# A change to a kernel

A Trainium2 kernel in raw Bass. Each change is traced through the code before it is run; then its result is given, and at the end why.

## The kernel

This version passes the check below. Parts that the changes do not touch are left out, as marked.

~~~python
from contextlib import ExitStack
import numpy as np
import concourse.bass as bass
from concourse import mybir
F32 = mybir.dt.float32
I32 = mybir.dt.int32
BF16 = mybir.dt.bfloat16
ALU = mybir.AluOpType
ACT = mybir.ActivationFunctionType
AX_X = mybir.AxisListType.X
RMAX = bass.bass_isa.ReduceOp.max
RADD = bass.bass_isa.ReduceOp.add
B, T, D = 8, 256, 128
TOK = B * T
P = 128
CHUNK = 512
NCHUNK = TOK // CHUNK
def high(ap):
    dims = "abcd"[:ap.ndim - 1]
    return ap.bitcast(BF16).rearrange(f"{' '.join(dims)} (n two) -> {' '.join(dims)} two n", two=2)[
        tuple(slice(None) for _ in dims) + (1,)]
STAGE_SEMAPHORES = []
class Memory:
    def __init__(self, nc, stack, tag):
        self.nc, self.stack, self.tag = nc, stack, tag
    def sb(self, name, shape, dt=F32):
        return self.stack.enter_context(self.nc.sbuf_tensor(f"{self.tag}_{name}", shape, dt))
    def ps(self, name, shape, dt=F32):
        return self.stack.enter_context(self.nc.psum_tensor(f"{self.tag}_{name}", shape, dt))
    def sem(self, name):
        sem = self.nc.alloc_semaphore(f"{self.tag}_{name}")
        if self.tag != "main":
            STAGE_SEMAPHORES.append(sem)
        return sem
# ... lines 35 to 37 left out
        def _(pool):
            nc.clear_and_free_semaphores(list(STAGE_SEMAPHORES))
            STAGE_SEMAPHORES.clear()
STEPS_IN_BODY = 4
def lstm_stage(nc, tag, src, dst, wx, wh, bias, h0, ident):
    with ExitStack() as stack:
        mem = Memory(nc, stack, tag)
        xw = mem.sb("xw", [P, T * 4 * B])
        gates = mem.sb("gates", [P, 4 * B])
        both = mem.sb("both", [P, 2 * B])
        half_bias = mem.sb("half_bias", [P, 4])
        w_scaled = mem.sb("w_scaled", [P, 4 * P])
        h_ring = mem.sb("h_ring", [P, STEPS_IN_BODY, B])
        h_rest, h_low = mem.sb("h_rest", [P, B]), mem.sb("h_low", [P, B], BF16)
        w_part = [mem.sb(f"w_part{n}", [P, 4 * P], BF16) for n in range(3)]
        w_rest = mem.sb("w_rest", [P, 4 * P])
        pre = mem.ps("pre", [P, 4, CHUNK])
        acc = mem.ps("acc", [P, 2, CHUNK])
        acc_o = mem.ps("acc_o", [P, 2, CHUNK])
        out_gate = mem.sb("out_gate", [P, B])
        o_psum = mem.sem("o_psum")
        cand_cell, state, tanh_c = gates[:, 2 * B:4 * B], gates[:, 3 * B:4 * B], pre[:, 3, 0:B]
        xw_psum, xw_act, xw_dve = mem.sem("xw_psum"), mem.sem("xw_act"), mem.sem("xw_dve")
        w_split = mem.sem("w_split")
        gates_psum, gates_ready = mem.sem("gates_psum"), mem.sem("gates_ready")
        mul_ready, cell_ready, tanh_ready = mem.sem("mul_ready"), mem.sem("cell_ready"), mem.sem("tanh_ready")
        h_ready, rest_ready, low_ready = mem.sem("h_ready"), mem.sem("rest_ready"), mem.sem("low_ready")
        table_ready, h_saved, bias_ready = mem.sem("table_ready"), mem.sem("h_saved"), mem.sem("bias_ready")
        FIRST, LAST = (0, 1, 3), (2,)
# ... lines 67 to 69 left out
        U = STEPS_IN_BODY
# ... lines 71 to 133 left out
                def split(u, s):
                    h = h_ring[:, u, :]
                    dve.wait_ge(h_ready, s)
                    nc.vector.tensor_tensor(h_rest[:, :], h, high(h), ALU.subtract).then_inc(rest_ready, 1)
                    dve.wait_ge(rest_ready, s)
                    nc.vector.tensor_tensor(h_low[:, :], h_rest[:, :], high(h_rest[:, :]), ALU.subtract).then_inc(low_ready, 1)
# ... lines 140 to 188 left out
SLOTS = 2 * TC
KN_EPS = 1e-6
BH = B // 2
# ... lines 192 to 196 left out
def recurrent_stages(nc, tag, x, y, wx, wh, bias, w_in, w_tok, w_q, beta_bias, w_out, sel_v, mask_r, mask_k, mask_q, mask_l, gate_sel,
                     r_wx, r_wh, r_bias, h0, ident, ident_bf):
    with ExitStack() as stack:
        mem = Memory(nc, stack, tag)
        cand_cell, tanh_c = mem.sb("cand_cell", [P, 2 * B]), mem.sb("tanh_c", [P, B])
        h_ring = mem.sb("h_ring", [P, SLOTS, B])
        h_rest, h_mid, h_low = mem.sb("h_rest", [P, B]), mem.sb("h_mid", [P, B], BF16), mem.sb("h_low", [P, B], BF16)
        w_part = [mem.sb(f"w_part{n}", [P, 4 * P], BF16) for n in range(3)]
        w_rest = mem.sb("w_rest", [P, 4 * P])
# ... lines 206 to 211 left out
        ssq, norm, inv = mem.sb("ssq", [P, HEADS2]), mem.sb("norm", [P, HEADS2]), mem.sb("inv", [P, HEADS2])
# ... lines 213 to 221 left out
        state, beta_s, pre = (mem.sb(n, [P, 4 * P]) for n in ("state", "beta_s", "pre"))
# ... lines 223 to 230 left out
        y_b, x_b = y.rearrange("p (b t) -> p b t", t=T), x.rearrange("p (b t) -> p b t", t=T)
# ... lines 232 to 254 left out
        def steps(wave, lo=0, hi=TC):
            return slice(wave * TC + lo, wave * TC + hi)
        BODIES = NTC + 4
        LSTM_PIECES = {0: (0,), 3: (1,), 4: (2,), 5: (3,)}, {1: (0, 1), 2: (2,), 4: (3,)}
# ... lines 259 to 609 left out
                nc.gpsimd.tensor_copy(w_part[0][:, :], wh).then_inc(s["w_split"], 1)
                pool.wait_ge(s["w_split"], 1)
                nc.gpsimd.tensor_tensor(w_rest[:, :], wh, w_part[0][:, :], ALU.subtract).then_inc(s["w_split"], 1)
                pool.wait_ge(s["w_split"], 2)
                nc.gpsimd.tensor_copy(w_part[1][:, :], w_rest[:, :]).then_inc(s["w_split"], 1)
                pool.wait_ge(s["w_split"], 3)
                nc.gpsimd.tensor_tensor(w_part[2][:, :], w_rest[:, :], w_part[1][:, :], ALU.subtract).then_inc(s["w_split"], 1)
# ... lines 617 to 647 left out
                    nc.vector.tensor_tensor(h_rest[:, :], h, high(h), ALU.subtract).then_inc(s["rest_ready"], 1)
                    dve.wait_ge(s["rest_ready"], n + 2)
                    nc.vector.tensor_tensor(h_low[:, :], h_rest[:, :], high(h_rest[:, :]), ALU.subtract).then_inc(s["low_ready"], 1)
# ... lines 651 to 662 left out
                    nc.vector.tensor_tensor(h_low[:, :], rest, h_mid[:, :], ALU.subtract).then_inc(s["low_ready"], 1)
# ... lines 664 to 735 left out
                nc.vector.tensor_copy(h_ring[:, SLOTS - 1, :], h0).then_inc(s["h_ready"], 1)
# ... lines 737 to 867 left out
NHEAD, HD = 16, 8
QUAD = 32
NQUAD = 4
RUNS = NHEAD // NQUAD
HALF = T // 2
SPAN = HALF + T
# ... lines 874 to 876 left out
    scale = float(HD) ** -0.5
# ... lines 878 to 880 left out
        mem = Memory(nc, stack, tag)
# ... lines 882 to 891 left out
        prob = mem.sb("prob", [P, 2, NQUAD, SPAN])
# ... lines 893 to 941 left out
                    nc.tensor.matmul(m_ps[:, 0:T], wo, heads_t[:, :], start=True, stop=True).then_inc(s["out_psum"], 1)
# ... lines 943 to 1144 left out
                    nc.vector.tensor_tensor(x[:, here(n)], m_ps[:, 0:T], x[:, here(n)], ALU.add).then_inc(s["x_added"], 1)
# ... lines 1146 to 1177 left out
        mem = Memory(nc, stack, tag)
        ps = mem.ps("ps", [P, 2, B])
        z, sig, h, gate = (mem.sb(n, [P, B]) for n in ("z", "sig", "h", "gate"))
        z_psum, sig_ready, z_ready, h_ready = (mem.sem(n) for n in ("z_psum", "sig_ready", "z_ready", "h_ready"))
        gate_psum, gate_ready, factor_ready, done = (mem.sem(n) for n in ("gate_psum", "gate_ready", "factor_ready", "done"))
        with nc.Block() as block:
            @block.tensor
            def _(pe):
                nc.tensor.matmul(ps[:, 0, :], w1, cond, start=True, stop=True).then_inc(z_psum, 1)
                pe.wait_ge(h_ready, 1)
                nc.tensor.matmul(ps[:, 1, :], w2, h[:, :], start=True, stop=True).then_inc(gate_psum, 1)
            @block.scalar
            def _(act):
                act.wait_ge(z_psum, 1)
                nc.scalar.activation(sig[:, :], ps[:, 0, :], ACT.Sigmoid, bias=b1).then_inc(sig_ready, 1)
                act.wait_ge(gate_psum, 1)
                nc.scalar.activation(gate[:, :], ps[:, 1, :], ACT.Sigmoid, bias=b2).then_inc(gate_ready, 1)
            @block.vector
            def _(dve):
                dve.wait_ge(sig_ready, 1)
                nc.vector.tensor_scalar(z[:, :], ps[:, 0, :], b1, None, ALU.add).then_inc(z_ready, 1)
                dve.wait_ge(z_ready, 1)
                nc.vector.tensor_tensor(h[:, :], z[:, :], sig[:, :], ALU.mult).then_inc(h_ready, 1)
                dve.wait_ge(gate_ready, 1)
                nc.vector.tensor_scalar(sig[:, :], gate[:, :], 1.0, None, ALU.add).then_inc(factor_ready, 1)
                dve.wait_ge(factor_ready, 1)
                nc.vector.tensor_tensor(dst.rearrange("p (b t) -> p b t", t=T), x.rearrange("p (b t) -> p b t", t=T),
                                        sig[:, :].unsqueeze(2).broadcast_to([P, B, T]), ALU.mult).then_inc(done, 1)
# ... lines 1206 to 1208 left out
    both = np.stack([cols, np.concatenate([cols[..., half:], cols[..., :half]], -1)], 1)
# ... lines 1210 to 1224 left out
NEXP = 8
TILES = CHUNK // P
FAR = 3.0e38
MAGIC = 1.5 * 2.0 ** 23
def over_experts(ap):
    return ap.unsqueeze(2).broadcast_to([P, TILES, NEXP])
def over_tiles(ap):
    return ap.unsqueeze(1).broadcast_to([P, TILES, NEXP])
def top2(nc, dve, score, rank, buf, one, picked, chain, at):
    best, buf2 = one
# ... lines 1235 to 1245 left out
        last = nc.vector.tensor_tensor(hit, buf, over_experts(best), ALU.is_equal)
# ... lines 1247 to 1257 left out
def expert_stage(nc, tag, src, x, router, w_gate, b_gate, w_up, b_up, w_down, b_down, rank, ident):
    glu = w_up is not None
    with ExitStack() as stack:
        mem = Memory(nc, stack, tag)
        y = mem.sb("y", [P, CHUNK])
        small = {n: mem.sb(n, [P, TILES, NEXP]) for n in ("prob", "buf", "buf2", "picked", "share", "score")}
        best, norm = mem.sb("best", [P, TILES]), mem.sb("norm", [P, TILES])
        prob, buf, buf2, picked, share, score = (small[n][:, :, :] for n in small)
        share_t = mem.sb("share_t", [NEXP, CHUNK])
        sig, part = mem.sb("sig", [P, 2, CHUNK]), mem.sb("part", [P, 2, CHUNK])
        hidden = mem.sb("hidden", [P, 2, 2, CHUNK])
        acc = mem.sb("acc", [P, TILES, P])
        h_ps = mem.ps("h_ps", [P, 4, CHUNK])
        out_ps = mem.ps("out_ps", [P, 2, TILES, P])
        log_ps, turn_ps = mem.ps("log_ps", [P, CHUNK]), mem.ps("turn_ps", [P, CHUNK])
        logits = log_ps[:, 0:TILES * NEXP].rearrange("p (a e) -> p a e", e=NEXP)
# ... lines 1274 to 1278 left out
        with nc.Block() as block:
            @block.gpsimd
            def _(pool):
                pool.sem_inc(s["log_psum"], 1)
                with pool.Fori(0, NCHUNK) as c:
                    pool.wait_ge(s["log_psum"], c + 1)
                    nc.gpsimd.tensor_copy(y[:, :], src[:, bass.ds(c * CHUNK, CHUNK)]).then_inc(s["y_ready"], 1)
            @block.tensor
            def _(pe):
                def first_layer(c, e):
                    here = src[:, bass.ds(c * CHUNK, CHUNK)]
                    for n in range(2):
                        unit = 2 * NEXP * c + 2 * e + n
# ... lines 1292 to 1302 left out
                def second_layer(c, e):
                    pe.wait_ge(s["h_ready"], 2 * NEXP * c + 2 * e + (4 if glu else 2))
                    if e >= 2:
                        pe.wait_ge(s["acc_ready"], TILES * (NEXP * c + e - 1))
                    for a in range(TILES):
                        for n in range(2):
                            last = nc.tensor.matmul(out_ps[:, e % 2, a, :], hidden[:, e % 2, n, a * P:(a + 1) * P],
                                                    w_down[:, e, n, :], start=(n == 0), stop=(n == 1))
                    last.then_inc(s["out_psum"], 1)
# ... lines 1312 to 1340 left out
            def _(act):
                with act.Fori(0, NCHUNK) as c:
                    act.wait_ge(s["exp_in"], c + 1)
                    nc.scalar.activation(prob, score, ACT.Exp).then_inc(s["exp_ready"], 1)
                    for e in range(NEXP):
                        for n in range(2):
                            unit = 2 * NEXP * c + 2 * e + n
                            act.wait_ge(s["h_psum"], unit + 1)
                            if glu:
                                nc.scalar.activation(sig[:, n, :], h_ps[:, 2 * n, :], ACT.Sigmoid,
                                                     bias=b_gate[:, e, n:n + 1]).then_inc(s["sig_ready"], 1)
                            else:
                                if e >= 2:
                                    act.wait_ge(s["out_psum"], NEXP * c + e - 1)
                                nc.scalar.activation(hidden[:, e % 2, n, :], h_ps[:, 2 * (e % 2) + n, :], ACT.Relu,
                                                     bias=b_gate[:, e, n:n + 1]).then_inc(s["h_ready"], 1)
            @block.vector
            def _(dve):
                dve.sem_inc(s["x_added"], 1)
                if glu:
                    dve.sem_inc(s["h_ready"], 2)
                chain = s["chain"]
                def route(c):
# ... lines 1364 to 1367 left out
                    nc.vector.tensor_tensor(score, logits, over_experts(best[:, :]), ALU.subtract).then_inc(s["exp_in"], 1)
# ... lines 1369 to 1380 left out
                    if glu:
                        nc.vector.tensor_tensor(buf, prob, picked, ALU.mult).then_inc(chain, 1)
                        dve.wait_ge(chain, at + 1)
                        nc.vector.tensor_reduce(norm[:, :], buf, AX_X, ALU.add).then_inc(chain, 1)
                        dve.wait_ge(chain, at + 2)
                        nc.vector.tensor_scalar(norm[:, :], norm[:, :], 1e-9, None, ALU.add).then_inc(chain, 1)
                        dve.wait_ge(chain, at + 3)
                        nc.vector.reciprocal(best[:, :], norm[:, :]).then_inc(chain, 1)
                        dve.wait_ge(chain, at + 4)
                        nc.vector.tensor_tensor(share, buf, over_experts(best[:, :]), ALU.mult).then_inc(s["share_ready"], 1)
                        nc.vector.sem_inc(chain, 1)
                    else:
                        nc.vector.tensor_tensor(share, prob, picked, ALU.mult).then_inc(s["share_ready"], 1)
                        nc.vector.sem_inc(chain, 1)
                def turned_shares(c):
                    dve.wait_ge(s["share_psum"], c + 1)
                    nc.vector.tensor_copy(share_t[:, :], turn_ps[0:NEXP, :]).then_inc(s["share_t_ready"], 1)
                def output_biases(c):
                    dve.wait_ge(s["bias_psum"], c + 1)
                    nc.vector.tensor_copy(acc[:, :, :].rearrange("p a d -> p (a d)"), log_ps[:, :]).then_inc(s["bias_ready"], 1)
                def hidden_layer(c, e):
                    for n in range(2):
                        unit = 2 * NEXP * c + 2 * e + n
                        dve.wait_ge(s["sig_ready"], unit + 1)
                        nc.vector.scalar_tensor_tensor(part[:, n, :], h_ps[:, 2 * n, :], b_gate[:, e, n:n + 1],
                                                       sig[:, n, :], ALU.add, ALU.mult).then_inc(s["part_ready"], 1)
                        dve.wait_ge(s["part_ready"], unit + 1)
                        if e >= 2:
                            dve.wait_ge(s["out_psum"], NEXP * c + e - 1)
                        nc.vector.scalar_tensor_tensor(hidden[:, e % 2, n, :], h_ps[:, 2 * n + 1, :],
                                                       b_up[:, e, n:n + 1], part[:, n, :], ALU.add,
                                                       ALU.mult).then_inc(s["h_ready"], 1)
                def add_expert(c, e):
                    dve.wait_ge(s["out_psum"], NEXP * c + e + 1)
                    if e == 0:
                        dve.wait_ge(s["bias_ready"], c + 1)
                    else:
                        dve.wait_ge(s["acc_ready"], TILES * (NEXP * c + e))
                    for a in range(TILES):
                        nc.vector.scalar_tensor_tensor(acc[:, a, :], out_ps[:, e % 2, a, :], share[:, a, e:e + 1],
                                                       acc[:, a, :], ALU.mult, ALU.add).then_inc(s["acc_ready"], 1)
                with dve.Fori(0, NCHUNK) as c:
                    route(c)
                    if glu:
                        hidden_layer(c, 0)
                    turned_shares(c)
                    if glu:
                        hidden_layer(c, 1)
                    output_biases(c)
                    for e in range(NEXP):
                        if glu and 1 <= e < NEXP - 1:
                            hidden_layer(c, e + 1)
                        add_expert(c, e)
# ... lines 1434 to 1439 stand in the diff
        cond_w = mem.sb("cond_w", [P, B, NEXP])
        t_bias = mem.sb("t_bias", [P, B, NEXP])
        y = mem.sb("y", [P, CHUNK])
        small = {n: mem.sb(n, [P, TILES, NEXP]) for n in ("prob", "buf", "buf2", "picked", "share", "score")}
        prob, buf, buf2, picked, share, score = (small[n][:, :, :] for n in small)
        best, norm, have, even = (mem.sb(n, [P, TILES]) for n in ("best", "norm", "have", "even"))
        sig, part = mem.sb("sig", [P, 2, CHUNK]), mem.sb("part", [P, 2, CHUNK])
        shared = mem.sb("shared", [P, 2, CHUNK])
        routed = mem.sb("routed", [P, NEXP // 2, CHUNK])
        acc = mem.sb("acc", [P, TILES, P])
        h_ps = mem.ps("h_ps", [P, 4, CHUNK])
        out_ps = mem.ps("out_ps", [P, 2, TILES, P])
        log_ps, turn_ps = mem.ps("log_ps", [P, CHUNK]), mem.ps("turn_ps", [P, CHUNK])
        logits = log_ps[:, 0:TILES * NEXP].rearrange("p (a e) -> p a e", e=NEXP)
        names = ("cond_w_ready", "t_psum", "t_bias_ready", "y_ready", "log_psum", "chain", "score_in", "prob_ready",
                 "s_psum", "sig_ready", "part_ready", "shared_ready", "r_psum", "routed_ready", "out_psum", "acc_ready",
                 "turn_psum", "dst_ready")
        s = {n: mem.sem(n) for n in names}
        ROUTE = TOP2_OPS + 9
        with nc.Block() as block:
            @block.gpsimd
            def _(pool):
                pool.sem_inc(s["log_psum"], 1)
                with pool.Fori(0, NCHUNK) as c:
                    pool.wait_ge(s["log_psum"], c + 1)
                    nc.gpsimd.tensor_copy(y[:, :], src[:, bass.ds(c * CHUNK, CHUNK)]).then_inc(s["y_ready"], 1)
            @block.tensor
            def _(pe):
# ... lines 1468 to 1470 left out
                with pe.Fori(0, NCHUNK) as c:
                    here = src[:, bass.ds(c * CHUNK, CHUNK)]
# ... lines 1473 to 1475 left out
                    last.then_inc(s["log_psum"], 1)
# ... lines 1477 to 1488 left out
                    last.then_inc(s["out_psum"], 1)
# ... lines 1490 to 1504 left out
            def _(act):
                with act.Fori(0, NCHUNK) as c:
# ... lines 1507 to 1515 left out
                    nc.scalar.activation(dst[:, bass.ds(c * CHUNK, CHUNK)], turn_ps[:, :], ACT.Identity,
                                         scale=1.0 / 3.0).then_inc(s["dst_ready"], 1)
            @block.vector
            def _(dve):
# ... lines 1520 to 1527 left out
                def route(c):
# ... lines 1529 to 1568 left out
                    nc.vector.tensor_copy(acc[:, :, :], out_ps[:, 0, :, :]).then_inc(s["acc_ready"], TILES)
# ... lines 1570 to 1578 left out
        mem = Memory(nc, stack, tag)
# ... lines 1580 to 1587 left out
        ps = mem.ps("ps", [P, NCHUNK, CHUNK])
        sizes_ready, all_ready, chain = mem.sem("sizes_ready"), mem.sem("all_ready"), mem.sem("chain")
# ... lines 1590 to 1592 left out
            def _(pool):
                pool.wait_ge(sizes_ready, 2)
                nc.gpsimd.partition_all_reduce(most_all[:, :], most[:, :], P, RMAX).then_inc(all_ready, 1)
                nc.gpsimd.partition_all_reduce(size_all[:, :], size[:, :], P, RADD).then_inc(all_ready, 1)
# ... lines 1597 to 1626 left out
            def _(pe):
                pe.wait_ge(chain, 10)
                for c in range(NCHUNK):
                    nc.tensor.matmul(ps[:, c, :], wq[:, :], xq[:, c * CHUNK:(c + 1) * CHUNK],
                                     start=True, stop=True).then_inc(out_psum, 1)
# ... lines 1632 to 1868 left out
            def _(act):
                nc.scalar.activation(size[:, :, :], xb, ACT.Abs).then_inc(size_ready, 1)
                act.wait_ge(p_ready, 1)
                nc.scalar.activation(p[:, :, :], p[:, :, :], ACT.Exp, scale=2.0).then_inc(exp_ready, 1)
# ... lines 1873 to 1920 left out
            def _(pe):
                with pe.Fori(0, B // 2) as i:
                    for u in range(2):
                        b = i * 2 + u
                        here = x[:, bass.ds(b * T, T)]
                        pe.wait_ge(z_ready, b + 1)
                        nc.tensor.matmul(z_ps[:, u, 0:T], v_all, here, start=True, stop=True).then_inc(z_psum, 1)
                        pe.wait_ge(dst_ready, b + 1)
                        nc.tensor.matmul(y_ps[:, u, 0:T], w, here, start=True, stop=False)
                        pe.wait_ge(z_ready, b + 3)
                        nc.tensor.matmul(y_ps[:, u, 0:T], u_all, z[:, u, :], start=False, stop=True).then_inc(y_psum, 1)
            @block.vector
            def _(dve):
                nc.vector.tensor_scalar(bias[:, :], cond, fc_bias, None, ALU.add).then_inc(bias_ready, 1)
                dve.sem_inc(z_ready, 2)
                dve.sem_inc(y_psum, 2)
                with dve.Fori(0, B // 2) as i:
                    for u in range(2):
                        b = i * 2 + u
                        dve.wait_ge(z_psum, b + 1)
                        dve.wait_ge(y_psum, b + 1)
                        nc.vector.tensor_scalar(z[:, u, :], z_ps[:, u, 0:T], pick[:, bass.ds(b, 1)], None,
                                                ALU.mult).then_inc(z_ready, 1)
            @block.scalar
            def _(act):
                act.sem_inc(dst_ready, 2)
                act.wait_ge(bias_ready, 1)
                with act.Fori(0, B // 2) as i:
                    for u in range(2):
                        b = i * 2 + u
                        act.wait_ge(y_psum, b + 3)
                        nc.scalar.activation(dst[:, bass.ds(b * T, T)], y_ps[:, u, 0:T], ACT.Gelu,
                                             bias=bias[:, bass.ds(b, 1)]).then_inc(dst_ready, 1)
# ... lines 1954 to 2235 left out
def packs(i):
# ... lines 2237 to 2242 left out
    base = {
# ... lines 2244 to 2248 left out
        "rank": np.tile(np.arange(NEXP, 0, -1, dtype=np.float32), (P, 1)),
# ... lines 2250 to 2278 left out
    l3 = {
# ... lines 2280 to 2292 left out
def packed(pack):
    total = sum(int(np.prod(a.shape[1:])) for a in pack.values())
    whole = np.zeros((P, total), np.float32)
# ... lines 2296 to 2302 left out
def views(buffer, places):
    letters = "abc"
    out = {}
    for name, (at, shape) in places.items():
        part = buffer[0:shape[0], at:at + int(np.prod(shape[1:]))]
        if len(shape) > 2:
            dims = letters[:len(shape) - 1]
            part = part.rearrange(f"p ({' '.join(dims)}) -> p {' '.join(dims)}", **dict(zip(dims, shape[1:])))
        out[name] = part
    return out
def program(nc, dram, out, places, first=0, last=8):
    STAGE_SEMAPHORES.clear()
    with ExitStack() as stack:
# ... lines 2316 to 2327 left out
        l1, l3 = views(odd_buf, places["l1"]), views(odd_buf, places["l3"])
        run_mask = base["run_mask"]
        ident, ones, rank, cond = base["ident"], base["ones"], base["rank"], base["cond"]
# ... lines 2331 to 2336 left out
                def _(pool):
                    if STAGE_SEMAPHORES:
                        nc.clear_and_free_semaphores(list(STAGE_SEMAPHORES))
                        STAGE_SEMAPHORES.clear()
                @block.sync
                def _(sp):
                    for dst, src, name in load:
                        sp.dma_start(dst, src).then_inc(loaded[name], 16)
                    if need:
                        sp.wait_ge(loaded[need[0]], 16 * need[1])
# ... lines 2347 to 2350 left out
            def _(dve):
                nc.vector.tensor_copy(ident_bf, ident)
                nc.vector.tensor_copy(mask_bf, base["mask"])
                nc.vector.tensor_copy(mask_t_bf, base["mask_t"])
# ... lines 2355 to 2366 left out
        if first <= 3 < last:
            routed_cond_stage(nc, "l1r", x, y, cond, l1["r_w"], l1["r_t"], l1["r_b"], l1["sw1"], l1["sw3"], l1["sw2"],
                              l1["rw1"], l1["rw2"], rank, ones, ident)
            expert_stage(nc, "l1f", y, x, l1["f_r"], l1["f_w1"], l1["f_b1"], None, None, l1["f_w2"], l1["f_b2"], rank, ident)
        between([(odd_buf[:, 0:widths["l3"]], dram["l3"], "l3")], ("l2", 1))
        if first <= 4 < last:
            recurrent_stages(nc, "l2r", x, y, l2["wx"], l2["wh"], l2["b"], l2["w_in"], l2["w_tok"], l2["w_q"],
                             l2["beta_bias"], l2["w_out"], l2["sel_v"], l2["mask_r"], l2["mask_k"], l2["mask_q"],
                             l2["mask_l"], l2["gate_sel"], l2["r_wx"], l2["r_wh"], l2["r_b"], cond, ident, ident_bf)
        decay_buf = mem.sb("decay", [P, RUNS, NQUAD, T + HALF])
        decay = decay_buf[:, :, :, :]
        between([(decay, dram["decay"], "decay")])
        if first <= 5 < last:
            bit_ffn_stage(nc, "l2f", y, x, l2["f_w"], ident, ident_bf)
        between((), ("l3", 1))
        between((), ("decay", 1))
        if first <= 6 < last:
# ... lines 2384 to 2392 stand in the diff
                sp.dma_start(out, x).then_inc(stored, 16)
                sp.wait_ge(stored, 16)
def host_arrays(inputs):
    i = {name: np.asarray(a) for name, a in inputs.items()}
    layers, decay = packs(i)
    arrays, places = {"x": np.ascontiguousarray(i["x"].transpose(2, 0, 1).reshape(D, TOK))}, {}
    for name, pack in layers.items():
        arrays[name], places[name] = packed(pack)
    arrays["decay"] = np.ascontiguousarray(decay)
    return arrays, places
def kernel(**inputs):
# ... lines 2404 to 2413 left out
~~~

## The check

Each version is built for the chip and then run in the instruction-level simulator with its race detector on. The run must end, and the outputs must be finite and agree with the reference within bounds. A version can fail by a data race, a semaphore race, a deadlock, NaN or inf, wrong values, a read of memory that it has not written, or a refusal by the build. The simulator fills memory that was never written with NaN and refuses most reads of bytes that still belong to an earlier tile. The race detector takes semaphore waits and drains, with what follows from them, as order. Queue order serves between TensorE's matmuls and transposes, except in the row-tile case below; on another engine it does not order a compute instruction's write after an earlier compute instruction's read, whatever the distance. It also counts as data races, when nothing orders them, two engines on one PSUM bank and 32-partition quadrant, reads included; two matmuls from different row tiles of one tiling mode into one bank and quadrant; and two Pool instructions in which different Q7 cores both read or both write the same 16 partitions, the cores being counted from each operand's start partition. A wait on an engine's compute instruction covers its earlier compute instructions. Most reads of SBUF or PSUM bytes last written under another tensor's name are refused, padding included.

## Change 1, to the kernel above

~~~diff
--- before.py
+++ after.py
@@ -1434,6 +1434,358 @@
                     dve.wait_ge(s["turn_psum"], c + 1)
                     here = x[:, bass.ds(c * CHUNK, CHUNK)]
                     nc.vector.tensor_tensor(here, turn_ps[:, :], here, ALU.add).then_inc(s["x_added"], 1)
+LW = 16
+LWAVES = T // LW
+IFG = 3 * LW * B
+def lstm_expert_stage(nc, tag, x, hs, wx, wh, bias, h0, router, w_gate, b_gate, w_up, b_up, w_down, b_down, rank, ident):
+    with ExitStack() as stack:
+        mem = Memory(nc, stack, tag)
+        gates, both = mem.sb("gates", [P, 4 * B]), mem.sb("both", [P, 2 * B])
+        state, tanh_c, out_gate = gates[:, 3 * B:4 * B], mem.sb("tanh_c", [P, B]), mem.sb("out_gate", [P, B])
+        half_bias, bias_wide = mem.sb("half_bias", [P, 4]), mem.sb("bias_wide", [P, CHUNK])
+        h_ring = mem.sb("h_ring", [P, 2 * LW, B])
+        h_rest, h_low = mem.sb("h_rest", [P, B]), mem.sb("h_low", [P, B], BF16)
+        w_scaled, w_rest = mem.sb("w_scaled", [P, 4 * P]), mem.sb("w_rest", [P, 4 * P])
+        w_part = [mem.sb(f"w_part{n}", [P, 4 * P], BF16) for n in range(3)]
+        wx_half = mem.sb("wx_half", [P, 4 * P])
+        small = {n: mem.sb(n, [P, TILES, NEXP]) for n in ("prob", "buf", "buf2", "picked", "share", "score")}
+        best, norm = mem.sb("best", [P, TILES]), mem.sb("norm", [P, TILES])
+        prob, buf, buf2, picked, share, score = (small[n][:, :, :] for n in small)
+        share_t = mem.sb("share_t", [NEXP, CHUNK])
+        silu, hidden = mem.sb("silu", [P, 2, CHUNK]), mem.sb("hidden", [P, 2, 2, CHUNK])
+        acc = mem.sb("acc", [P, TILES, P])
+        bank = [mem.ps(f"bank{n}", [P, CHUNK]) for n in range(2)]
+        gate_ps, up_ps = mem.ps("gate_ps", [P, 2, CHUNK]), mem.ps("up_ps", [P, 2, CHUNK])
+        out_ps = mem.ps("out_ps", [P, 2, TILES, P])
+        logits = out_ps[:, 0, 0, 0:TILES * NEXP].rearrange("p (a e) -> p a e", e=NEXP)
+        whole = [out_ps[:, k, :, :].rearrange("p a d -> p (a d)") for k in range(2)]
+        names = ("bias_half", "bias_wide_ready", "w_split", "wx_ready", "opened", "biased", "table_ready", "gates_psum", "o_psum",
+                 "gates_ready", "o_ready", "mul_ready", "cell_ready", "tanh_ready", "h_ready", "rest_ready", "low_ready", "saved",
+                 "log_psum", "exp_in", "exp_ready", "chain", "share_ready", "share_psum", "share_t_ready", "down_bias_psum", "acc_set",
+                 "gate_psum", "up_psum", "silu_ready", "hid_ready", "out_psum", "acc_ready", "turn_psum", "x_added")
+        s = {n: mem.sem(n) for n in names}
+        x_b = x.rearrange("p (b t) -> p b t", t=T)
+        FIRST, OUT_GATE = (0, 1, 3), 2
+        QUARTER_STEPS = T // NCHUNK
+        MOE_STEPS = 57
+        FIRST_BLOCK, BLOCK = 3, 6
+        CHAIN = 21
+        BIAS_STEPS, INPUT_STEPS = (1, 2), (4, 6, 8, 10)
+        def ifg(n, lo=0, hi=3):
+            w, m = divmod(n, LW)
+            return bank[w % 2][:, (3 * m + lo) * B:(3 * m + hi) * B]
+        def o_gate(n):
+            w, m = divmod(n, LW)
+            return bank[1 - w % 2][:, IFG + m * B:IFG + (m + 1) * B]
+        def experts_at(n):
+            c, q = divmod(n, QUARTER_STEPS)
+            return (c - 1, q) if c >= 1 and q < MOE_STEPS else None
+        def tokens(c, a=None):
+            lo, hi = (c * CHUNK, (c + 1) * CHUNK) if a is None else (c * CHUNK + a * P, c * CHUNK + (a + 1) * P)
+            return hs[:, lo:hi]
+        with nc.Block() as block:
+            @block.gpsimd
+            def _(pool):
+                nc.gpsimd.tensor_scalar(w_scaled[:, 0:3 * P], wh[:, 0:3 * P], 0.25, None, ALU.mult).then_inc(s["w_split"], 1)
+                nc.gpsimd.tensor_scalar(w_scaled[:, 3 * P:4 * P], wh[:, 3 * P:4 * P], 0.5, None, ALU.mult).then_inc(s["w_split"], 1)
+                pool.wait_ge(s["w_split"], 2)
+                nc.gpsimd.tensor_copy(w_part[0][:, :], w_scaled[:, :]).then_inc(s["w_split"], 1)
+                pool.wait_ge(s["w_split"], 3)
+                nc.gpsimd.tensor_tensor(w_rest[:, :], w_scaled[:, :], w_part[0][:, :], ALU.subtract).then_inc(s["w_split"], 1)
+                pool.wait_ge(s["w_split"], 4)
+                nc.gpsimd.tensor_copy(w_part[1][:, :], w_rest[:, :]).then_inc(s["w_split"], 1)
+                pool.wait_ge(s["w_split"], 5)
+                nc.gpsimd.tensor_tensor(w_part[2][:, :], w_rest[:, :], w_part[1][:, :], ALU.subtract).then_inc(s["w_split"], 1)
+                for w in range(LWAVES):
+                    pool.wait_ge(s["h_ready"], (w + 1) * LW + 1)
+                    nc.gpsimd.tensor_scalar(hs[:, w * LW * B:(w + 1) * LW * B],
+                                            h_ring[:, w % 2 * LW:(w % 2 + 1) * LW, :].rearrange("p t b -> p (t b)"), 0.5, None,
+                                            ALU.mult).then_inc(s["saved"], 1)
+            @block.tensor
+            def _(pe):
+                def inputs(w, at):
+                    g = (FIRST + (OUT_GATE,))[at]
+                    if w >= 1:
+                        pe.wait_ge(s["o_ready"], (w - 1) * LW + INPUT_STEPS[at] + 1)
+                    pe.wait_ge(s["biased"], 2 * w + (2 if at == 3 else 1))
+                    if at < 3:
+                        into = bank[w % 2][:, 0:IFG].rearrange("p (t g b) -> p g t b", g=3, b=B)[:, at, :, :]
+                    else:
+                        into = bank[1 - w % 2][:, IFG:CHUNK].rearrange("p (t b) -> p t b", b=B)
+                    nc.tensor.matmul(into, wx_half[:, g * P:(g + 1) * P], x_b[:, :, w * LW:(w + 1) * LW].rearrange("p b t -> p t b"),
+                                     start=False, stop=False, skip_group_check=True)
+                def step_products(n):
+                    w, m = divmod(n, LW)
+                    h_parts = high(h_ring[:, (n - 1) % (2 * LW), :]), high(h_rest[:, :]), h_low[:, :]
+                    if m == BIAS_STEPS[1] + 1 and w + 1 < LWAVES:
+                        pe.wait_ge(s["biased"], 2 * (w + 1) + 2)
+                    for k in range(3):
+                        pe.wait_ge(s[("h_ready", "rest_ready", "low_ready")[k]], n + 1)
+                        for at, g in enumerate(FIRST):
+                            for part in range(3 - k):
+                                last = nc.tensor.matmul(ifg(n, at, at + 1), w_part[part][:, g * P:(g + 1) * P], h_parts[k],
+                                                        start=False, stop=(k == 2), skip_group_check=True)
+                    last.then_inc(s["gates_psum"], 1)
+                    if m == BIAS_STEPS[0] + 1 and w + 1 < LWAVES:
+                        pe.wait_ge(s["biased"], 2 * (w + 1) + 1)
+                    for k in range(3):
+                        for part in range(3 - k):
+                            last = nc.tensor.matmul(o_gate(n), w_part[part][:, OUT_GATE * P:(OUT_GATE + 1) * P], h_parts[k],
+                                                    start=False, stop=(k == 2), skip_group_check=True)
+                    last.then_inc(s["o_psum"], 1)
+                def first_layer(c, e, n, which):
+                    unit = 2 * (NEXP * c + e) + n
+                    if which == 0:
+                        if unit >= 2:
+                            pe.wait_ge(s["silu_ready"], unit - 1)
+                        nc.tensor.matmul(gate_ps[:, n, :], w_gate[:, e, n * P:(n + 1) * P], tokens(c), start=True,
+                                         stop=True).then_inc(s["gate_psum"], 1)
+                    else:
+                        if unit >= 2:
+                            pe.wait_ge(s["hid_ready"], unit - 1)
+                        nc.tensor.matmul(up_ps[:, n, :], w_up[:, e, n * P:(n + 1) * P], tokens(c), start=True,
+                                         stop=True).then_inc(s["up_psum"], 1)
+                def second_layer(c, e, part):
+                    pe.wait_ge(s["hid_ready"], 2 * (NEXP * c + e + 1))
+                    if e == 0:
+                        pe.wait_ge(s["exp_in"], c + 1)
+                    elif e == 1:
+                        pe.wait_ge(s["acc_set"], c + 1)
+                    else:
+                        pe.wait_ge(s["acc_ready"], 2 * (NEXP * c + e - 1))
+                    for a in (2 * part, 2 * part + 1):
+                        for n in range(2):
+                            last = nc.tensor.matmul(out_ps[:, e % 2, a, :], hidden[:, e % 2, n, a * P:(a + 1) * P],
+                                                    w_down[:, e, n, :], start=(n == 0), stop=(n == 1))
+                    last.then_inc(s["out_psum"], 1)
+                def experts(c, q):
+                    if q == 0:
+                        pe.wait_ge(s["saved"], (c + 1) * QUARTER_STEPS // LW)
+                        if c >= 1:
+                            pe.wait_ge(s["x_added"], c)
+                        for a in range(TILES):
+                            last = nc.tensor.matmul(logits[:, a, :], tokens(c, a), router, start=True, stop=True)
+                        last.then_inc(s["log_psum"], 1)
+                    if q == 9:
+                        pe.wait_ge(s["share_ready"], c + 1)
+                        for a in range(TILES):
+                            last = nc.tensor.transpose(whole[1][0:NEXP, a * P:(a + 1) * P], share[:, a, :], ident)
+                        last.then_inc(s["share_psum"], 1)
+                    if q == 11:
+                        pe.wait_ge(s["share_t_ready"], c + 1)
+                        for a in range(TILES):
+                            last = nc.tensor.matmul(out_ps[:, 1, a, :], share_t[:, a * P:(a + 1) * P], b_down, start=True, stop=True)
+                        last.then_inc(s["down_bias_psum"], 1)
+                    e, at = divmod(q - FIRST_BLOCK, BLOCK)
+                    if 0 <= e < NEXP and at < 4:
+                        first_layer(c, e, at // 2, at % 2)
+                    if 1 <= e < NEXP and at >= 4:
+                        second_layer(c, e - 1, at - 4)
+                    if e == NEXP and at < 2:
+                        second_layer(c, NEXP - 1, at)
+                    if q == 55:
+                        pe.wait_ge(s["acc_ready"], 2 * NEXP * (c + 1))
+                        for a in range(TILES):
+                            last = nc.tensor.transpose(out_ps[:, 0, a, :], acc[:, a, :], ident)
+                        last.then_inc(s["turn_psum"], 1)
+                pe.wait_ge(s["wx_ready"], 2)
+                for k in range(2):
+                    last = nc.tensor.matmul(bank[k][:, :], wx_half[:, 0:P], x[:, 0:CHUNK], start=True, stop=True, skip_group_check=True)
+                last.then_inc(s["opened"], 1)
+                for at in range(4):
+                    inputs(0, at)
+                pe.wait_ge(s["w_split"], 6)
+                for n in range(T):
+                    step_products(n)
+                    w, m = divmod(n, LW)
+                    if w + 1 < LWAVES:
+                        for at in range(4):
+                            if m == INPUT_STEPS[at]:
+                                inputs(w + 1, at)
+                    if experts_at(n):
+                        experts(*experts_at(n))
+                for q in range(MOE_STEPS):
+                    experts(NCHUNK - 1, q)
+            @block.scalar
+            def _(act):
+                def write_bias(w, which):
+                    if which == 0:
+                        nc.scalar.activation(bank[w % 2][:, 0:IFG], bias_wide[:, 0:IFG], ACT.Identity).then_inc(s["biased"], 1)
+                    else:
+                        nc.scalar.activation(bank[1 - w % 2][:, IFG:CHUNK], bias_wide[:, IFG:CHUNK], ACT.Identity).then_inc(s["biased"], 1)
+                def experts(c, q):
+                    e, at = divmod(q - FIRST_BLOCK, BLOCK)
+                    if 0 <= e < NEXP and at in (1, 3):
+                        n = at // 2
+                        unit = 2 * (NEXP * c + e) + n
+                        act.wait_ge(s["gate_psum"], unit + 1)
+                        if unit >= 2:
+                            act.wait_ge(s["hid_ready"], unit - 1)
+                        nc.scalar.activation(silu[:, n, :], gate_ps[:, n, :], ACT.Silu, bias=b_gate[:, e, n:n + 1]).then_inc(s["silu_ready"], 1)
+                    if q == 2:
+                        act.wait_ge(s["exp_in"], c + 1)
+                        nc.scalar.activation(prob, score, ACT.Exp).then_inc(s["exp_ready"], 1)
+                act.wait_ge(s["opened"], 1)
+                act.wait_ge(s["bias_wide_ready"], 4)
+                for which in range(2):
+                    write_bias(0, which)
+                act.wait_ge(s["cell_ready"], 1)
+                nc.scalar.activation(tanh_c[:, :], state, ACT.Silu).then_inc(s["table_ready"], 1)
+                act.wait_ge(s["table_ready"], 1)
+                for n in range(T):
+                    w, m = divmod(n, LW)
+                    act.wait_ge(s["gates_psum"], n + 1)
+                    nc.scalar.activation(gates[:, 0:3 * B], ifg(n), ACT.Tanh).then_inc(s["gates_ready"], 1)
+                    act.wait_ge(s["o_psum"], n + 1)
+                    nc.scalar.activation(out_gate[:, :], o_gate(n), ACT.Tanh).then_inc(s["o_ready"], 1)
+                    act.wait_ge(s["cell_ready"], n + 2)
+                    nc.scalar.activation(tanh_c[:, :], state, ACT.Tanh, scale=0.5).then_inc(s["tanh_ready"], 1)
+                    if w + 1 < LWAVES and m in BIAS_STEPS:
+                        write_bias(w + 1, BIAS_STEPS.index(m))
+                    if experts_at(n):
+                        experts(*experts_at(n))
+                for q in range(MOE_STEPS):
+                    experts(NCHUNK - 1, q)
+            @block.vector
+            def _(dve):
+                chain = s["chain"]
+                def split(n):
+                    h = h_ring[:, n % (2 * LW), :]
+                    dve.wait_ge(s["h_ready"], n + 2)
+                    nc.vector.tensor_tensor(h_rest[:, :], h, high(h), ALU.subtract).then_inc(s["rest_ready"], 1)
+                    dve.wait_ge(s["rest_ready"], n + 2)
+                    nc.vector.tensor_tensor(h_low[:, :], h_rest[:, :], high(h_rest[:, :]), ALU.subtract).then_inc(s["low_ready"], 1)
+                def route(c, part):
+                    at = CHAIN * c
+                    if part == 0:
+                        dve.wait_ge(s["log_psum"], c + 1)
+                        nc.vector.tensor_reduce(best[:, :], logits, AX_X, ALU.max).then_inc(chain, 1)
+                        dve.wait_ge(chain, at + 1)
+                        nc.vector.tensor_tensor(score, logits, over_experts(best[:, :]), ALU.subtract).then_inc(s["exp_in"], 1)
+                    if part == 1:
+                        dve.wait_ge(s["exp_ready"], c + 1)
+                        nc.vector.tensor_reduce(norm[:, :], prob, AX_X, ALU.add).then_inc(chain, 1)
+                        dve.wait_ge(chain, at + 2)
+                        nc.vector.reciprocal(best[:, :], norm[:, :]).then_inc(chain, 1)
+                        dve.wait_ge(chain, at + 3)
+                        nc.vector.tensor_tensor(prob, prob, over_experts(best[:, :]), ALU.mult).then_inc(chain, 1)
+                        dve.wait_ge(chain, at + 4)
+                        nc.vector.tensor_copy(score, prob).then_inc(chain, 1)
+                    if part == 2:
+                        dve.wait_ge(chain, at + 5)
+                        nc.vector.tensor_reduce(best[:, :], score, AX_X, ALU.max).then_inc(chain, 1)
+                        dve.wait_ge(chain, at + 6)
+                        nc.vector.tensor_tensor(buf, score, over_experts(best[:, :]), ALU.is_equal).then_inc(chain, 1)
+                        dve.wait_ge(chain, at + 7)
+                        nc.vector.tensor_tensor(buf, buf, over_tiles(rank), ALU.mult).then_inc(chain, 1)
+                        dve.wait_ge(chain, at + 8)
+                        nc.vector.tensor_reduce(best[:, :], buf, AX_X, ALU.max).then_inc(chain, 1)
+                    if part == 3:
+                        dve.wait_ge(chain, at + 9)
+                        nc.vector.tensor_tensor(picked, buf, over_experts(best[:, :]), ALU.is_equal).then_inc(chain, 1)
+                        dve.wait_ge(chain, at + 10)
+                        nc.vector.scalar_tensor_tensor(score, picked, -FAR, score, ALU.mult, ALU.add).then_inc(chain, 1)
+                        dve.wait_ge(chain, at + 11)
+                        nc.vector.tensor_reduce(best[:, :], score, AX_X, ALU.max).then_inc(chain, 1)
+                        dve.wait_ge(chain, at + 12)
+                        nc.vector.tensor_tensor(buf, score, over_experts(best[:, :]), ALU.is_equal).then_inc(chain, 1)
+                    if part == 4:
+                        dve.wait_ge(chain, at + 13)
+                        nc.vector.tensor_tensor(buf, buf, over_tiles(rank), ALU.mult).then_inc(chain, 1)
+                        dve.wait_ge(chain, at + 14)
+                        nc.vector.tensor_reduce(best[:, :], buf, AX_X, ALU.max).then_inc(chain, 1)
+                        dve.wait_ge(chain, at + 15)
+                        nc.vector.tensor_tensor(buf2, buf, over_experts(best[:, :]), ALU.is_equal).then_inc(chain, 1)
+                        dve.wait_ge(chain, at + 16)
+                        nc.vector.tensor_tensor(picked, picked, buf2, ALU.add).then_inc(chain, 1)
+                    if part == 5:
+                        dve.wait_ge(chain, at + 17)
+                        nc.vector.tensor_tensor(buf, prob, picked, ALU.mult).then_inc(chain, 1)
+                        dve.wait_ge(chain, at + 18)
+                        nc.vector.tensor_reduce(norm[:, :], buf, AX_X, ALU.add).then_inc(chain, 1)
+                        dve.wait_ge(chain, at + 19)
+                        nc.vector.tensor_scalar(norm[:, :], norm[:, :], 1e-9, None, ALU.add).then_inc(chain, 1)
+                        dve.wait_ge(chain, at + 20)
+                        nc.vector.reciprocal(best[:, :], norm[:, :]).then_inc(chain, 1)
+                        dve.wait_ge(chain, at + 21)
+                        if c >= 1:
+                            dve.wait_ge(s["share_psum"], c)
+                        nc.vector.tensor_tensor(share, buf, over_experts(best[:, :]), ALU.mult).then_inc(s["share_ready"], 1)
+                def hidden_layer(c, e, n):
+                    unit = 2 * (NEXP * c + e) + n
+                    dve.wait_ge(s["silu_ready"], unit + 1)
+                    dve.wait_ge(s["up_psum"], unit + 1)
+                    if unit >= 4:
+                        dve.wait_ge(s["out_psum"], unit - 2 - n)
+                    nc.vector.scalar_tensor_tensor(hidden[:, e % 2, n, :], up_ps[:, n, :], b_up[:, e, n:n + 1], silu[:, n, :], ALU.add,
+                                                   ALU.mult).then_inc(s["hid_ready"], 1)
+                def add_expert(c, e, part):
+                    dve.wait_ge(s["out_psum"], 2 * (NEXP * c + e) + 2)
+                    if e == 0:
+                        dve.wait_ge(s["acc_set"], c + 1)
+                    else:
+                        dve.wait_ge(s["acc_ready"], 2 * (NEXP * c + e - 1) + part + 1)
+                    for a in (2 * part, 2 * part + 1):
+                        last = nc.vector.scalar_tensor_tensor(acc[:, a, :], out_ps[:, e % 2, a, :], share[:, a, e:e + 1],
+                                                              acc[:, a, :], ALU.mult, ALU.add)
+                    last.then_inc(s["acc_ready"], 1)
+                def experts(c, q):
+                    if 1 <= q <= 4:
+                        route(c, q - 1)
+                    if q in (6, 8):
+                        route(c, 4 + (q - 6) // 2)
+                    e, at = divmod(q - FIRST_BLOCK, BLOCK)
+                    if 0 <= e < NEXP and at in (2, 4):
+                        hidden_layer(c, e, (at - 2) // 2)
+                    if q == 10:
+                        dve.wait_ge(s["share_psum"], c + 1)
+                        if c >= 1:
+                            dve.wait_ge(s["down_bias_psum"], c)
+                        nc.vector.tensor_copy(share_t[:, :], whole[1][0:NEXP, :]).then_inc(s["share_t_ready"], 1)
+                    if q == 12:
+                        dve.wait_ge(s["down_bias_psum"], c + 1)
+                        if c >= 1:
+                            dve.wait_ge(s["turn_psum"], c)
+                        nc.vector.tensor_copy(acc[:, :, :].rearrange("p a d -> p (a d)"), whole[1]).then_inc(s["acc_set"], 1)
+                    if 2 <= e <= NEXP and at in (0, 1):
+                        add_expert(c, e - 2, at)
+                    if q in (53, 54):
+                        add_expert(c, NEXP - 1, q - 53)
+                    if q == 56:
+                        dve.wait_ge(s["turn_psum"], c + 1)
+                        here = x_b[:, :, c * QUARTER_STEPS:(c + 1) * QUARTER_STEPS].rearrange("p b t -> p t b")
+                        nc.vector.tensor_tensor(here, whole[0].rearrange("p (t b) -> p t b", b=B), here, ALU.add).then_inc(s["x_added"], 1)
+                nc.vector.tensor_scalar(wx_half[:, 0:3 * P], wx[:, 0:3 * P], 0.5, None, ALU.mult).then_inc(s["wx_ready"], 1)
+                nc.vector.tensor_copy(wx_half[:, 3 * P:4 * P], wx[:, 3 * P:4 * P]).then_inc(s["wx_ready"], 1)
+                nc.vector.tensor_scalar(half_bias[:, 0:3], bias[:, 0:3], 0.5, None, ALU.mult).then_inc(s["bias_half"], 1)
+                nc.vector.tensor_copy(half_bias[:, 3:4], bias[:, 3:4]).then_inc(s["bias_half"], 1)
+                dve.wait_ge(s["bias_half"], 2)
+                for at, g in enumerate(FIRST):
+                    nc.vector.tensor_copy(bias_wide[:, 0:IFG].rearrange("p (t g b) -> p g t b", g=3, b=B)[:, at, :, :],
+                                          half_bias[:, g:g + 1].unsqueeze(2).broadcast_to([P, LW, B])).then_inc(s["bias_wide_ready"], 1)
+                nc.vector.tensor_copy(bias_wide[:, IFG:CHUNK].rearrange("p (t b) -> p t b", b=B),
+                                      half_bias[:, OUT_GATE:OUT_GATE + 1].unsqueeze(2).broadcast_to([P, LW, B])).then_inc(s["bias_wide_ready"], 1)
+                nc.vector.memset(state, 0.0).then_inc(s["cell_ready"], 1)
+                nc.vector.tensor_scalar(h_ring[:, 2 * LW - 1, :], h0, 2.0, None, ALU.mult).then_inc(s["h_ready"], 1)
+                split(-1)
+                for n in range(T):
+                    dve.wait_ge(s["gates_ready"], n + 1)
+                    nc.vector.scalar_tensor_tensor(both[:, :], gates[:, 0:2 * B], 1.0, gates[:, 2 * B:4 * B], ALU.add,
+                                                   ALU.mult).then_inc(s["mul_ready"], 1)
+                    dve.wait_ge(s["mul_ready"], n + 1)
+                    nc.vector.scalar_tensor_tensor(state, both[:, B:2 * B], 0.5, both[:, 0:B], ALU.mult,
+                                                   ALU.add).then_inc(s["cell_ready"], 1)
+                    dve.wait_ge(s["tanh_ready"], n + 1)
+                    if n % LW == 0 and n >= 2 * LW:
+                        dve.wait_ge(s["saved"], n // LW - 1)
+                    nc.vector.scalar_tensor_tensor(h_ring[:, n % (2 * LW), :], out_gate[:, :], 1.0, tanh_c[:, :], ALU.add,
+                                                   ALU.mult).then_inc(s["h_ready"], 1)
+                    if n + 1 < T:
+                        split(n)
+                    if experts_at(n):
+                        experts(*experts_at(n))
+                for q in range(MOE_STEPS):
+                    experts(NCHUNK - 1, q)
 def routed_cond_stage(nc, tag, src, dst, cond, router, router_t, router_bias, sw1, sw3, sw2, rw1, rw2, rank, ones, ident):
     with ExitStack() as stack:
         mem = Memory(nc, stack, tag)
@@ -2384,9 +2736,8 @@
             low_rank_cond_stage(nc, "l3c", x, y, l3["c_w"], l3["u_all"], l3["v_all"], l3["pick"], l3["c_b"], cond)
             retention_stage(nc, "l3a", y, x, l3["wq"], l3["wk"], l3["wv"], l3["wg"], l3["cos"], l3["sin"], decay, l3["head_mean"], run_mask)
         if first <= 7 < last:
-            lstm_stage(nc, "l3r", x, y, l3["wx"], l3["wh"], l3["b"], cond, ident)
-            expert_stage(nc, "l3f", y, x, l3["f_r"], l3["f_wg"], l3["f_bg"], l3["f_wu"], l3["f_bu"], l3["f_wd"], l3["f_bd"],
-                         rank, ident)
+            lstm_expert_stage(nc, "l3r", x, y, l3["wx"], l3["wh"], l3["b"], cond, l3["f_r"], l3["f_wg"], l3["f_bg"], l3["f_wu"],
+                              l3["f_bu"], l3["f_wd"], l3["f_bd"], rank, ident)
         with nc.Block() as block:
             @block.sync
             def _(sp):
~~~

### Trace

1. Hunks.
   - Hunk 1 adds `lstm_expert_stage`. It has SBUF tiles `gates`, `h_ring`, `bias_wide`, the route tiles, `silu`, `hidden` and `acc`, and PSUM `bank0`, `bank1`, `gate_ps`(2), `up_ps`(2) and `out_ps`(2). It has 35 semaphores, and streams on Pool, PE, ACT and DVE.
   - Hunk 2 replaces the two calls `lstm_stage` and `expert_stage` of layer l3 by the one fused call. `y` becomes `hs`, and `x` stays the input and residual.

2. Space. PSUM takes 1+1+2+2+2 = 8 banks of 2 KiB, all of them; the old `expert_stage` took 4+2+1+1 = 8. In SBUF, the largest new tiles are `hidden` 8 KiB and `silu` 4 KiB, and the whole is about 30 KiB. The old stage held `xw` of 256*32*4 = 32 KiB alone. Space closes.

3. Arithmetic. `FIRST = (0, 1, 3)` gives columns i, f, g.
   - `gates[:, 0:3 * B]` holds tanh(i/2), tanh(f/2), tanh(g), and `state` (3B:4B) holds 2c.
   - `both` = [(ti+1)g, (tf+1)2c]; `state` = 0.5*second + first = 2c'.
   - `tanh_c` uses `scale=0.5`, so `h_ring` = 2h, the weights are 0.25 (i,f,o) and 0.5 (g), and the start is `h0` times 2.
   - `hs` is scaled by 0.5. The values fit.

4. PSUM seeding. Does ACT's bias survive the first `start=False` matmul? By the Trainium skill's PSUM page, ACT writes leave the bits alone, and a matmul without the first flag adds where the bit is set.
   - The opening matmuls write all 512 columns of both banks with `start=True`, and nothing later uses start there, so the bits stay set.
   - ACT waits `opened`; PE `inputs(0, at)` waits `biased` 1 or 2. Input and step products add on top. Closed.

5. Bank layout. `IFG` = 384. Wave w keeps ifg in `bank[w % 2]` and o in columns 384:512 of the other bank.
   - Bias w+1, part 0 (m=1) goes to `bank[(w+1)%2][0:384]`, whose old ifg of wave w-1 is finished. Part 1 (m=2) goes to `bank[w%2][384:512]`, the dead o of wave w-1. No live column is overwritten.

6. Bank collisions of ACT against PE.
   - ACT writes at m=1 after `o_psum` n+1. PE then does step m=2's ifg in `bank[w%2]`, and before the o products waits `biased` 2(w+1)+1.
   - ACT writes part 1 after m=2; PE at m=3 waits `biased` 2(w+1)+2 before any ifg product.
   - Counts: wave 0 gives 2, wave 1 gives 3 and 4. With w=0 the waits are 3 and 4.
   - `inputs(w+1, at)` at m=4,6,8,10 waits `o_ready` w*16+m+1 = n+1, so ACT has ended both its reads of step n.
   - While ACT reads ifg(n), PE writes o(n) in the other bank. While ACT reads o(n), PE's next step is held by `h_ready` n+2, which follows ACT's tanh. At the wave edge (n=15 to 16) the same chain holds. Closed.

7. Recurrence. `split(-1)` waits `h_ready` 1; slot -1%32 = 31 is the slot initialised.
   - PE step n waits n+1 on each of h, rest, low. The overwrite of `h_rest` in `split(n)` follows `tanh_ready` n+1, hence `o_psum` n+1, hence PE's reads.
   - `out_gate` and `tanh_c` are rewritten only after the `h_ready` that consumed them, through PE.
   - Ring reuse at n=32 waits `saved` 1; at n=240, `saved` 14 (waves 0 to 13). Pool wave 15 needs `h_ready` 257 = 1+256. Closed.

8. Schedule: `QUARTER_STEPS` 64, chunk c runs at steps 64(c+1)+q, q<57, and chunk 3 in the tail.
   - q=0: PE waits `saved` 4(c+1); the required `h_ready` 64(c+1)+1 comes from step 64(c+1)-1. It also waits `x_added` c.
   - DVE route parts run at q=1,2,3,4,6,8; ACT Exp at q=2 needs `exp_in` from q=1. DVE at q=2 needs ACT's q=2, with no return wait.
   - Increments of `chain`: 1, 4, 4, 4, 4, 4 = 21 = `CHAIN`. Each wait names the preceding count.

9. Route reuse. Could `best` be overwritten while `score` reads it? Part 1 waits `exp_ready`, which follows `exp_in`. Could `share` at q=8 overwrite values that `add_expert` of c-1 still reads? `log_psum` c+1 follows PE's `x_added` c wait, which follows all those adds. Closed for `buf`, `norm`, `prob` by the same path.

10. `out_ps` bank 0: logits at q=0, and DVE's read ends at `exp_in`. `second_layer(c,0)` at q=13 waits that. Bank 1: share transposes q=9, DVE copy q=10, bias matmul q=11 after `share_t_ready`, DVE copy q=12; `second_layer(c,1)` at q=19 waits `acc_set`. For e>=2, wait `acc_ready` 2(8c+e-1) means expert e-2 is added. At q=9 of the next chunk bank 1's last reader, expert 7, was covered at q=55 by 16(c+1). Each DVE read of a bank waits for both parts: 2(8c+e)+2. Closed.

11. Expert units. Gate at waits `silu_ready` unit-1, up waits `hid_ready` unit-1, and ACT waits `hid_ready` unit-1 before overwriting `silu`.
   - `hidden` waits `out_psum` unit-2-n = 2(E-1), experts through E-2. Unit 5 (E=2, n=1) gives 2, which is right.
   - Second layer of e runs at q=13+6e and 14+6e, add at 15+6e and 16+6e; expert 7 has 51,52 and 53,54. Turn is at 55 and the x add at 56. Every wait points at an earlier q, or in one q runs PE to ACT to DVE. No cycle is found, and the tail keeps the same order.

12. `x` hazards. DVE's add for chunk 0 at step 120 writes t 0..63 of each b; PE's `inputs` at step 120 (w=7, m=8) reads t 128..143. The bytes are disjoint, although the strided ranges interleave. The earlier PE reads of t 0..63, `opened` included, precede `turn_psum`. The output returns to the (b t) layout through `p b t -> p t b`; `hs` is (t b) throughout. Closed.

13. Operands.
   - Pool touches SBUF only, all from partition 0, with waits between dependent Pool instructions.
   - Each DVE instruction has one PSUM tensor at most. `tensor_scalar`, `scalar_tensor_tensor` and broadcasts are of forms already used by the kernel.
   - Matmul outputs stay inside a bank; 128 columns of stride 24 and 1 are within 512.
   - `ACT.Silu` is listed by the Trainium skill's ScalarE page as a function; its argument gate+b_gate gives the former `part`. Whether the simulator evaluates it is not shown. The layout of `w_up` and `w_gate` is in lines left out.

14. Weighing. No fault was found. The riskiest new access is ACT's bias write into a bank that PE will use for o products; `pe.wait_ge(s["biased"], 2 * (w + 1) + 1)` closes it, and the has_written bits from the opening matmuls make the seed good. What remains is `Silu` and the unseen weight shapes. The forecast is a pass.

Verdict before the run: it passes the check (chance of passing: 82 in 100).

### Result

The version passed the check. It also gave the right result on a Trainium2 chip.

## Why change 1 passed

A near version failed with a data race:

~~~text
PsumBankConflict: PSUM bank conflict (core 0): DVE READ(l3r_out_ps) and the earlier PE WRITE(l3r_out_ps) both use PSUM bank 6, partitions 0-31, and nothing orders them: the earlier instruction is PE instruction #23247 and engine DVE is only synchronized with PE instructions through #23243.
Prior Instruction I-36979 :  PE Matmult out=[dt.float32@l3r_out_ps_set+384:[[1024, 128], [1, 128]]] in=[dt.float32@main_odd_layers_set+7605:[[9653, 128], [1, 128]], dt.float32@l3r_hidden_set+896:[[2048, 128], [1, 128]]] start_tensor_calc=False stop_tensor_calc=True tile_size=(128, 128) tile_position=(0, 0)  update:S[l3r_out_psum]++1
[cut]
~~~

From that version to this one:

~~~diff
--- before.py
+++ after.py
@@ -1468,5 +1468,5 @@
         FIRST, OUT_GATE = (0, 1, 3), 2
         QUARTER_STEPS = T // NCHUNK
-        MOE_STEPS = 56
+        MOE_STEPS = 57
         FIRST_BLOCK, BLOCK = 3, 6
         CHAIN = 21
@@ -1584,5 +1584,5 @@
                     if e == NEXP and at < 2:
                         second_layer(c, NEXP - 1, at)
-                    if q == 54:
+                    if q == 55:
                         pe.wait_ge(s["acc_ready"], 2 * NEXP * (c + 1))
                         for a in range(TILES):
@@ -1721,5 +1721,5 @@
                                                    ALU.mult).then_inc(s["hid_ready"], 1)
                 def add_expert(c, e, part):
-                    dve.wait_ge(s["out_psum"], 2 * (NEXP * c + e) + part + 1)
+                    dve.wait_ge(s["out_psum"], 2 * (NEXP * c + e) + 2)
                     if e == 0:
                         dve.wait_ge(s["acc_set"], c + 1)
@@ -1748,11 +1748,9 @@
                             dve.wait_ge(s["turn_psum"], c)
                         nc.vector.tensor_copy(acc[:, :, :].rearrange("p a d -> p (a d)"), whole[1]).then_inc(s["acc_set"], 1)
-                    if 1 <= e < NEXP and at == 5:
-                        add_expert(c, e - 1, 0)
-                    if 2 <= e <= NEXP and at == 0:
-                        add_expert(c, e - 2, 1)
-                    if q in (52, 53):
-                        add_expert(c, NEXP - 1, q - 52)
-                    if q == 55:
+                    if 2 <= e <= NEXP and at in (0, 1):
+                        add_expert(c, e - 2, at)
+                    if q in (53, 54):
+                        add_expert(c, NEXP - 1, q - 53)
+                    if q == 56:
                         dve.wait_ge(s["turn_psum"], c + 1)
                         here = x_b[:, :, c * QUARTER_STEPS:(c + 1) * QUARTER_STEPS].rearrange("p b t -> p t b")
~~~

The easiest place to break was one bank of `out_ps` holding all four token tiles of an expert. `second_layer` fills it in two parts, two matmul pairs each, and `add_expert` reads it in two parts. Bank and quadrant, not address, decide a conflict; both the Trainium skill's PSUM page and the message say so. `dve.wait_ge(s["out_psum"], 2 * (NEXP * c + e) + 2)` makes even the part 0 add wait until both parts are written.

The near version waited for `2 * (NEXP * c + e) + part + 1`, and its `add_expert(c, e - 1, 0)` stood at `at == 5`, the same slot as `second_layer`'s part 1. So DVE could read tiles 0 and 1 while PE wrote tiles 2 and 3. The message fits: the matmul writes `l3r_out_ps_set+384`, tile 3, from `l3r_hidden_set+896`, which is `hidden` parity 0, n = 1, tile 3. That is the last matmul of part 1 of an even expert. The DVE instruction is cut; likely it is that expert's part 0 add.

In the other direction, for e >= 2, `second_layer` refills a bank only after `pe.wait_ge(s["acc_ready"], 2 * (NEXP * c + e - 1))`, which covers both adds of expert e - 2. The later schedule, `at in (0, 1)`, places the adds after both parts; the wait is what supplies the order.

The trace in hindsight. The forecast was right. Step 10 decided it: it says each DVE read of a bank waits for both parts, `2(8c+e)+2`, which is exactly the wait the near version lacked. Step 14 ranked ACT's bias write as riskiest; the near version's run points to `out_ps` instead, though step 6 closes the bias writes soundly. Recounts agree: 21 increments of `chain`, 35 semaphores, second layer of e at 13+6e and 14+6e with expert 7 at 51 and 52, `saved` 14 at n = 240. The pass settles step 13's open doubts about `ACT.Silu` and the weight layouts that rested on left-out lines; the chip's right result settles them there too.

To carry over. When one accumulation tile is written and drained in halves, check that the reader's wait covers every write that TensorE may still have in flight to that PSUM bank and quadrant, not just the half being read.
